# A change to a kernel

A Trainium2 kernel in raw Bass. Each change is traced through the code before it is run; then its result is given, and at the end why.

## The inputs

From the reference program:

~~~python
kernel_name = 'mk_xattn_ffn_d1_seqx_r8_3a9cbd'
~~~

The reference program's inputs, by name, type and shape:

~~~text
x: float32 [16, 64, 512]
ctx_4096: float32 [16, 64, 512]
L0_xattn_Wq: float32 [512, 4096]
L0_xattn_Wk: float32 [512, 1024]
L0_xattn_Wv: float32 [512, 1024]
L0_xattn_Wo: float32 [4096, 512]
L0_xattn_q_norm_w: float32 [128]
L0_xattn_k_norm_w: float32 [128]
L0_ffn_w_gate: float32 [1376, 512]
L0_ffn_w_up: float32 [1376, 512]
L0_ffn_w_down: float32 [512, 1376]
~~~

## The kernel

This version passes the check below. Parts that the changes do not touch are left out, as marked.

~~~python
from contextlib import ExitStack
import numpy as np
import concourse.bass as bass
from concourse import mybir
P = 128
TOK, HID = 1024, 512
TILES = TOK // P
KC = HID // P
GROUPS, HPG, HD = 8, 4, 128
NQ = 64
FF = 1376
FFC = -(-FF // P)
FFL = FF - (FFC - 1) * P
UNITS = GROUPS * TILES
LEAD = 6
ORDER = [(0, t) for t in range(LEAD)]
for i in range(TILES - LEAD):
    ORDER += [(1, i), (0, LEAD + i)]
ORDER += [(1, t) for t in range(TILES - LEAD, TILES)] + [(g, t) for g in range(2, GROUPS) for t in range(TILES)]
FIRST = [ORDER.index((g, 0)) for g in range(GROUPS)]
OPENING = ORDER.index((0, TILES - 1)) + 1
WK, WQ, WO = KC * HD, KC * HPG * HD, HPG * HID
WG = 2 * WK + WQ + WO
QCOL, OCOL = 2 * WK, 2 * WK + WQ
MAT_K, MAT_V, MAT_Q, MAT_O = range(4)
PIECES = ((0, 512, MAT_K), (512, 512, MAT_V),
          (1024, 704, MAT_Q), (1728, 672, MAT_Q), (2400, 672, MAT_Q),
          (3072, 704, MAT_O), (3776, 672, MAT_O), (4448, 672, MAT_O))
NP = len(PIECES)
PARTS = (((0, 2), (2, 5), (5, 8)), ((0, 5), (5, 8))) + (((0, 8),),) * (GROUPS - 2)
MATS = (((0, 2), (2, 3), (3, 4)), ((0, 3), (3, 4))) + (((0, 4),),) * (GROUPS - 2)
CHAINS = [(g, part) for g in range(GROUPS) for part in range(len(PARTS[g]))]
FPAD = 11 * 512
GSTRIDE = FPAD // KC
TCH = 704
TURNS = 3 * FPAD // TCH
GUN = 344
CTX_SETS = ((0, 1), (1, 2), (2, 4), (4, 6), (6, 8))
CTX_UNITS = (2, 4)
K_EPS = [(0, 0, 1), (0, 1, 2), (0, 2, 4), (0, 4, 6), (1, 0, 6), (0, 6, 8), (1, 6, 8)] + [(g, 0, TILES) for g in range(2, GROUPS)]
O_INV = [(0, 0, 4), (0, 4, 6), (0, 6, 8)] + [(g, 0, TILES) for g in range(1, GROUPS)]
A_FIRST = OPENING
T_FIRST = A_FIRST + TURNS + 2
LAST_PARTS = (range(0, 5), range(5, FFC))
X_FIRST = UNITS - 4
H_ON_DVE = (0, TILES - 2, TILES - 1)
# ... lines 47 to 50 left out
ALU = mybir.AluOpType
ACT = mybir.ActivationFunctionType
AX = mybir.AxisListType
LIFT = 2.0 ** 13
MAGIC = 1.5 * 2.0 ** 23
LN_EPS, RMS_EPS, Q_EPS = 1e-5, 1e-6, 1e-5
EXPONENT = 0x7F800000
SQRT_BITS = 190 << 23
TOP, LAT = 2.0 ** 14, 2.0 ** 10
V_DROP = 2.0 ** -13
NORM_MIN = 1e-20
EPS_ROOT = (HD * RMS_EPS) ** 0.5 / LIFT
H_DEQS = (slice(10, 11), slice(13, 14))
X_MAX, X_SCALE, X_INV, X_DEQ, X_DEQ_G, X_DEQ_U = slice(0, 1), slice(1, 2), slice(3, 4), slice(4, 6), slice(4, 5), slice(5, 6)
H_MAX, H_SCALE, H_INV, H_MAX_A, H_MAX_B = (slice(i, i + 1) for i in (6, 7, 9, 11, 12))
def abs_in_unit(n):
    return [n - A_FIRST] if 0 <= n - A_FIRST < TURNS else []
def turns_of(n):
    return [n - T_FIRST] if 0 <= n - T_FIRST < TURNS else []
def tile_at(n):
    return ORDER[n][1] if n < UNITS and ORDER[n][0] == 0 else None
def step_of(table, n):
    g, t = ORDER[n]
    return next(i for i, (h, a, b) in enumerate(table) if h == g and a <= t < b) + 1
def stats_in(n):
    g, j = n // TILES + 1, n % TILES
    if g == 1:
        return [(0, 5), (0, 6), (0, 7)] if n == 0 else \
            [(1, i) for i in {1: (0, 1, 2), 2: (3, 4), 4: (5,), 5: (6, 7)}.get(j, ())]
    return [(g, i) for i in {0: (0, 1), 1: (2, 3), 2: (4, 5), 3: (6, 7)}.get(j, ()) if g < GROUPS]
def splits_in(n):
    g, j = n // TILES + 1, n % TILES
    if n in (2, 3):
        return [(0, i) for i in ((5, 6), (7,))[n - 2]]
    if n <= TILES:
        return [(1, i) for i in {4: (0, 1), 5: (2, 3, 4), 7: (5, 6), 8: (7,)}.get(n, ())]
    now = [(g - 1, i) for i in {0: (6,), 1: (7,)}.get(j, ()) if g > 2]
    return now + [(g, i) for i in {5: (0, 1), 6: (2, 3), 7: (4, 5)}.get(j, ()) if g < GROUPS]
def chain_in(n):
    g, j = n // TILES + 1, n % TILES
    if n < TILES:
        return {1: (0, 2), 3: (1, 0), 6: (1, 1)}.get(n)
    return (g, 0) if g < GROUPS and j == 4 else None
def chain_no(g, part):
    return CHAINS.index((g, part))
def pieces_of(g, part):
    return PARTS[g][part]
def mats(g, part):
    return MATS[g][part]
def build(nc, x, ctx_t, w_attn, norm_w, w_ffn, out):
    es = ExitStack()
    with es:
        def sb(name, shape, dt, stack=es):
            return stack.enter_context(nc.sbuf_tensor(name, shape, dt))
        def sem(name):
            return es.enter_context(nc.semaphore(name))
# ... lines 107 to 119 left out
        wait_carrier = sb("wait_carrier", [P, 1], F32)
        ln_stat = sb("ln_stat", [P, 2, 6], F32)
        ln_mv = sb("ln_mv", [P, 2, 2], F32)
        ln_r = sb("ln_r", [P, 2, 4], F32)
        asum = sb("asum", [P, TURNS], F32)
        fstat = sb("fstat", [P, 16], F32)
        fsum, wsc, winv = fstat[:, 0:3], fstat[:, 4:7], fstat[:, 8:11]
        xn = sb("xn", [P, 2, HID], F32)
        fq = sb("fq", [P, 2, 16], F32)
        magic_col = sb("magic_col", [P, 1], F32)
        kvt = sb("kvt", [P, 2, KC, TILES, 2 * P], F16)
        ws = sb("ws", [P, 2, 2, WG], F16)
        early = ExitStack()
        ctx_raw = sb("ctx_raw", [P, TILES, HID], F32, early)
        f_raw = sb("f_raw", [P, 2, TCH], F32, early)
        w_junk = sb("w_junk", [P, 3, TCH], BF16, early)
        c_junk = sb("c_junk", [P, 2, HID], BF16, early)
        xs = sb("xs", [P, 2, 2, HID], F16, early)
        early.close()
# ... lines 139 to 141 left out
        hid = sb("hid", [P, 2, FF], F32)
        hq = sb("hq", [P, 2, FFC * P], BF16)
        hqt = sb("hqt", [P, 2, FFC, P], BF16)
# ... lines 145 to 197 left out
        def bank(name):
            return es.enter_context(nc.psum_tensor(name, [P, 512], F32))
        b_kv, b_q, b_s, b_pt, b_ot, b_o = (bank(f"b_{x}") for x in ("kv", "q", "s", "pt", "ot", "o"))
        b_up = es.enter_context(nc.psum_tensor("b_up", [P, 2, 512], F32))
# ... lines 202 to 206 left out
        b_wstats = (b_ot[:, 0:4],) + (b_up[:, 0, TILES:TILES + 4],) * (GROUPS - 1)
        def sems(names):
            return [sem(name) for name in names.split()]
        def row_of_sems(name, count):
            return [sem(f"{name}{i}") for i in range(count)]
# ... lines 212 to 237 left out
        t_scaled, t_clipped, t_done = sems("t_scaled t_clipped t_done")
        x_max_done, x_clipped, x_inv_done, x_deq_done, x_rounded, x_int_done, xqt_mm, xqt_done = sems(
            "x_max_done x_clipped x_inv_done x_deq_done x_rounded x_int_done xqt_mm xqt_done")
        gu_mm, silu_done, h_done, h_part_max = sems("gu_mm silu_done h_done h_part_max")
        h_max_done, h_clipped, h_inv_done, h_deq_done, h_rounded, h_int_done, hqt_mm, hqt_done = sems(
            "h_max_done h_clipped h_inv_done h_deq_done h_rounded h_int_done hqt_mm hqt_done")
        d_mm, res_done = sems("d_mm res_done")
        xqt_in, hqt_in = sems("xqt_in0 xqt_in1"), sems("hqt_in0 hqt_in1")
        pad_done, h_pool_done = sems("pad_done h_pool_done")
        def need(eng, s, count):
            if not isinstance(count, int) or count > 0:
                eng.wait_ge(s, count)
        def w_cols(g, lo, c0, width):
            return ws[:, g % 2, int(lo), c0:c0 + width]
        def w_loaded(g, i):
            c0, width, _ = PIECES[i]
            return (w_raw if g else w0_raw)[:, c0:c0 + width]
        def w_piece(g, lo, i):
            c0, width, _ = PIECES[i]
            return w_cols(g, lo, c0, width)
        def scale_of(i):
            m = PIECES[i][2]
            return w_s[:, m:m + 1]
        def scaled(g, i):
            part = next(p for p, (a, b) in enumerate(PARTS[g]) if a <= i < b)
            return chain_no(g, part) + 1
        def pair(t, c):
            return b_pairs[c % 2 if t == 0 else (4 * (t - 1) + c) % len(b_pairs)]
        def used_by(t, c):
            k = 4 * t + c
            return 0 if k == 6 else k - 1 if k < 6 else k - 2
        def ctx_set(t):
            return next(c for c, (a, b) in enumerate(CTX_SETS) if a <= t < b)
        def tile_cols(rows, t):
            if isinstance(t, int):
                return rows[:, t * HID:(t + 1) * HID]
            return rows[:, bass.ds(t * HID, HID)]
        def ctx_rows(lo, t):
            return (kvt[:, int(lo), :, t, 3 * NQ * b:3 * NQ * b + NQ] for b in range(2))
        def ctx_loaded(t):
            return (ctx_raw[:, t, :].rearrange("p (k b r) -> p k b r", k=KC, b=2)[:, :, b, :] for b in range(2))
        def lat_rows(t):
            return kvt[:, :, :, t, NQ:NQ + P].rearrange("p a k r -> p (a k) r")
        def kv_cols(lo, k, t, b):
            return kvt[:, int(lo), k, t, b * P:(b + 1) * P]
        def lat_cols(lo, k, t):
            return kvt[:, int(lo), k, t, NQ:NQ + P]
# ... lines 285 to 287 left out
            def load_w(g, i):
                c0, width, _ = PIECES[i]
                src = w_attn[g * P:(g + 1) * P, c0:c0 + width]
                if g >= 2:
                    sp.wait_ge(w_lo_done, (g - 1) * NP + i + 1)
                sp.dma_start(w_loaded(g, i), src).then_inc(w_in[i] if g else w0_in[i], 16)
            def load_ctx(t):
                sp.dma_start(ctx_raw[:, t, :], ctx_t[t]).then_inc(ctx_in[t], 16)
            def load_x(t):
                sp.dma_start(acc[:, t * HID:(t + 1) * HID], x[t * P:(t + 1) * P, :]).then_inc(x_in[t], 16)
            def load_abs(a):
                need(sp, abs_done, a - 1)
                sp.dma_start(f_raw[:, a % 2, :], w_ffn[:, a * TCH:(a + 1) * TCH]).then_inc(abs_in[a % 2], 16)
            def load_tern(t):
                if t < 2:
                    sp.wait_ge(abs_done, TURNS)
                else:
                    sp.wait_ge(t_clipped, t - 1)
                sp.dma_start(f_raw[:, t % 2, :], w_ffn[:, t * TCH:(t + 1) * TCH]).then_inc(tern_in[t % 2], 16)
            def turn_lat(t):
                sp.wait_ge(lat_hi_done, t + 1)
                sp.wait_ge(lat_lo_done, t + 1)
                sp.dma_start_transpose(lat_rows(t), xs[:, t % 2, :, :].rearrange("p a c -> p (a c)")).then_inc(lat_in[t % 2], 16)
            def turn_q(n):
                sp.wait_ge(qs_lo_done, n + 1)
                need(sp, s_mm, n)
                for b in range(2):
                    sp.dma_start_transpose(qt[:, b, :, :],
                                           qs[b * NQ:(b + 1) * NQ, :, :].rearrange("p a c -> p (a c)")).then_inc(qt_in, 16)
            def turn_k(n):
                sp.wait_ge(ks_lo_done, n + 1)
                need(sp, s_mm, n - 1)
                sp.dma_start_transpose(kt[:, n % 2, :, :], ks[:, :, :].rearrange("p a c -> p (a c)")).then_inc(kt_in[n % 2], 16)
            def turn_p(n):
                sp.wait_ge(ps_lo_done, n + 1)
                need(sp, pv_mm, n - 1)
                sp.dma_start_transpose(pt[:, n % 2, :, :, :].rearrange("p a i r -> p (a i) r"),
                                       ps[:, :, :].rearrange("p a c -> p (a c)")).then_inc(pt_in[n % 2], 16)
# ... lines 326 to 374 left out
            def store(t):
                sp.wait_ge(res_done, t + 1)
                sp.dma_start(out[t * P:(t + 1) * P, :], res[:, t % 2, :]).then_inc(out_done[t % 2], 16)
            def turn_x(t):
                sp.wait_ge(x_int_done, t + 1)
                sp.wait_ge(gu_mm, 4 * (t - 1))
                sp.dma_start_transpose(xqt[:, t % 2, :, :], xq[:, t % 2, :]).then_inc(xqt_in[t % 2], 16)
            def turn_h(t):
                if t in H_ON_DVE:
                    sp.wait_ge(h_int_done, H_ON_DVE.index(t) + 1)
                else:
                    sp.wait_ge(h_pool_done, t)
                need(sp, d_mm, t - 1)
                sp.dma_start_transpose(hqt[:, t % 2, :, :], hq[:, t % 2, :]).then_inc(hqt_in[t % 2], 16)
# ... lines 389 to 410 left out
            def ln_power(t, i):
                pool.wait_ge(aggr_done, t + 1)
                pool.tensor_scalar(ln_r[:, i, 0:1], ln_mv[:, i, 1:2], LN_EPS, LAT ** -2, ALU.add, ALU.mult).then_inc(var_done, 1)
                pool.wait_ge(var_done, t + 1)
                pool.tensor_tensor(ln_r[:, i, 1:2], ln_r[:, i, 0:1], half[:, 0:1], ALU.pow).then_inc(ln_done, 1)
            def low_lat(t):
                pool.wait_ge(lat_hi_done, t + 1)
                pool.tensor_tensor(xs[:, t % 2, 1, :], xn[:, t % 2, :], xs[:, t % 2, 0, :], ALU.subtract).then_inc(lat_lo_done, 1)
# ... lines 419 to 438 left out
            def k_power(n):
                g, t = ORDER[n]
                pool.wait_ge(k_eps_done, step_of(K_EPS, n))
                pool.wait_ge(k_sq_done, n + 1)
                pool.tensor_tensor(k_v[:, :], k_ss[:, :], k_eps[:, g % 2, t, :], ALU.add).then_inc(k_sum_done, 1)
                pool.wait_ge(k_sum_done, n + 1)
                need(pool, kn_done, 2 * n)
                pool.tensor_tensor(k_r[:, :], k_v[:, :], half[:, 0:2], ALU.pow).then_inc(k_r_done, 1)
            def q_power(n):
                g = ORDER[n][0]
                if n == FIRST[g]:
                    pool.wait_ge(q_eps_done, g + 1)
                pool.wait_ge(q_sq_done, n + 1)
                pool.tensor_tensor(q_v[:, :], q_ss[:, :], q_eps[:, g % 2, :], ALU.add).then_inc(q_sum_done, 1)
                pool.wait_ge(q_sum_done, n + 1)
                need(pool, qn_done, n)
                pool.tensor_tensor(q_r[:, :], q_v[:, :], half[:, :], ALU.pow).then_inc(q_r_done, 1)
            def low_k(n):
                pool.wait_ge(ks_hi_done, n + 1)
                pool.tensor_tensor(ks[:, 1, :], kn[:, :, :].rearrange("p b d -> p (b d)"), ks[:, 0, :],
                                   ALU.subtract).then_inc(ks_lo_done, 1)
            def low_q(n):
                pool.wait_ge(qs_hi_done, n + 1)
                pool.tensor_tensor(qs[:, 1, :], qn[:, :, :].rearrange("p h d -> p (h d)"), qs[:, 0, :],
                                   ALU.subtract).then_inc(qs_lo_done, 1)
            def low_p(n):
                pool.wait_ge(ps_hi_done, n + 1)
                pool.tensor_tensor(ps[:, 1, :], prob[:, :, :].rearrange("p i k -> p (i k)"), ps[:, 0, :],
                                   ALU.subtract).then_inc(ps_lo_done, 1)
# ... lines 468 to 500 left out
            def int_h(t, i):
                pool.wait_ge(h_rounded, t + 1)
                if t >= 2:
                    pool.wait_ge(hqt_in[i], 16 * (t // 2))
                pool.tensor_tensor(hq[:, i, 0:FF], hid[:, i, :], magic_col[:, :].to_broadcast([P, FF]), ALU.subtract).then_inc(h_pool_done, 1)
# ... lines 506 to 513 left out
        def _(act):
# ... lines 515 to 525 left out
            def split_w(g, i):
                act.wait_ge(w_s_done, scaled(g, i))
                act.activation(w_piece(g, False, i), w_loaded(g, i), ACT.Copy, scale=scale_of(i)).then_inc(w_hi_done, 1)
            def c_squares(t):
                act.wait_ge(ctx_in[t], 16)
                need(act, c_sq_done, t - 1)
                act.activation(c_junk[:, t % 2, :], ctx_raw[:, t, :], ACT.Square, accum_out=c_ss[:, t:t + 1]).then_inc(c_sq_done, 1)
            def split_ctx(t):
                act.wait_ge(c_s_done, ctx_set(t) + 1)
                for dst, src in zip(ctx_rows(False, t), ctx_loaded(t)):
                    act.activation(dst, src, ACT.Copy, scale=c_s[:, t:t + 1]).then_inc(ctx_hi_done, 1)
            def split_lat(t):
                act.wait_ge(xn_done, t + 1)
                if t >= 2:
                    act.wait_ge(lat_in[t % 2], 16 * (t // 2))
                act.activation(xs[:, t % 2, 0, :], xn[:, t % 2, :], ACT.Copy).then_inc(lat_hi_done, 1)
            def tern(t):
                act.wait_ge(tern_in[t % 2], 16 * (t // 2 + 1))
                act.wait_ge(wsc_done, 2)
                m = t * TCH // FPAD
                act.activation(f_raw[:, t % 2, :], f_raw[:, t % 2, :], ACT.Identity, scale=winv[:, m:m + 1],
                               bias=magic_col[:, :]).then_inc(t_scaled, 1)
            def abs_sums(a):
                act.wait_ge(abs_in[a % 2], 16 * (a // 2 + 1))
                act.activation(f_raw[:, a % 2, :], f_raw[:, a % 2, :], ACT.Abs,
                               accum_out=asum[:, a:a + 1]).then_inc(abs_done, 1)
# ... lines 552 to 566 left out
            def high_ot(n):
                act.wait_ge(pv_mm, n + 1)
                act.activation(ot[:, 0, :], b_ot[:, :], ACT.Copy, scale=1.0 / TOP).then_inc(ot_hi_done, 1)
            def exps(n):
                act.wait_ge(neg_done, n + 1)
                need(act, ps_lo_done, n)
                for i in range(4):
                    e = act.activation(prob[:, i, :], b_s[:, i * P:(i + 1) * P], ACT.Exp,
                                       bias=s_neg[:, i:i + 1], scale=s_scale, accum_out=p_sum[:, i:i + 1])
                e.then_inc(exp_done, 1)
            def squares_q(n):
                act.wait_ge(q_mm, n + 1)
                need(act, q_sum_done, n)
                for h in range(HPG):
                    i = act.activation(sq_junk[:, 2 + h, :], b_qs[n % 2][:, h * HD:(h + 1) * HD], ACT.Square,
                                       scale=1.0 / LIFT, accum_out=q_ss[:, h:h + 1])
                i.then_inc(q_sq_done, 1)
# ... lines 584 to 605 left out
            def x_norm(t, i):
                act.wait_ge(ln_done, t + (TILES + 1))
                act.activation(xn[:, i, :], tile_cols(acc, t), ACT.Identity, scale=ln_r[:, i, 1:2],
                               bias=ln_r[:, i, 3:4]).then_inc(xn_done, 1)
            def round_x(t, i):
                act.wait_ge(x_inv_done, t + 1)
                act.activation(xn[:, i, :], xn[:, i, :], ACT.Identity, scale=fq[:, i, X_INV],
                               bias=magic_col[:, :]).then_inc(x_rounded, 1)
            def copy_xqt(t, i):
                act.wait_ge(xqt_mm, t + 1)
                act.activation(xqt[:, i, :, :].rearrange("p k r -> p (k r)"), b_xqt, ACT.Copy).then_inc(xqt_done, 1)
            def silu(t, i, c):
                act.wait_ge(gu_mm, 4 * t + (c + 1))
                if c == 0:
                    act.wait_ge(x_deq_done, t + 1)
                if 4 * t + c >= 2:
                    act.wait_ge(h_done, 4 * t + (c - 1))
                act.activation(gated[:, c % 2, :], pair(t, c)[0][:, 0:GUN], ACT.Silu,
                               scale=fq[:, i, X_DEQ_G]).then_inc(silu_done, 1)
            def round_h(t, i):
                act.wait_ge(h_inv_done, t + 1)
                act.activation(hid[:, i, :], hid[:, i, :], ACT.Identity, scale=fq[:, i, H_INV],
                               bias=magic_col[:, :]).then_inc(h_rounded, 1)
            def last_round_h():
                act.wait_ge(h_inv_done, TILES)
                for chunks in LAST_PARTS:
                    cols = slice(chunks[0] * P, min((chunks[-1] + 1) * P, FF))
                    act.activation(hid[:, 1, cols], hid[:, 1, cols], ACT.Identity, scale=fq[:, 1, H_INV],
                                   bias=magic_col[:, :]).then_inc(h_rounded, 1)
            def last_copy_hqt():
                last = hqt[:, 1, :, :].rearrange("p c r -> p (c r)")
                b = LAST_PARTS[1]
                act.wait_ge(hqt_mm, 1)
                act.activation(last[:, 0:b[0] * P], b_pt[:, 0:b[0] * P // 2].bitcast(BF16), ACT.Copy).then_inc(hqt_done, 1)
                act.wait_ge(hqt_mm, 2)
                full = len(b) - 1
                act.activation(last[:, b[0] * P:b[-1] * P], b_ot[:, 0:full * P // 2].bitcast(BF16), ACT.Copy)
                act.activation(last[0:FFL, b[-1] * P:FFC * P], b_ot[0:FFL, full * P // 2:(full + 1) * P // 2].bitcast(BF16),
                               ACT.Copy).then_inc(hqt_done, 1)
            def ff_step(t, i):
                if t < TILES:
                    silu(t, i, 0)
                if t + 1 < TILES:
                    round_x(t + 1, 1 - i)
                if t < TILES:
                    silu(t, i, 1)
                    round_h(t - 1, 1 - i)
                    silu(t, i, 2)
                if t + 2 < TILES:
                    x_norm(t + 2, i)
                if t < TILES:
                    silu(t, i, 3)
                if t == TILES:
                    last_round_h()
                    last_copy_hqt()
            def x_work(n):
                for i in range(2):
                    if n == X_FIRST + i + 1:
                        x_norm(i, i)
                    elif n == X_FIRST + i + 3:
                        round_x(i, i)
            def x_work(n):
                for i in range(2):
                    if n == X_FIRST + i + 1:
                        x_norm(i, i)
                    elif n == X_FIRST + i + 3:
                        round_x(i, i)
# ... lines 673 to 704 left out
                for a in abs_in_unit(n):
                    abs_sums(a)
                for t in turns_of(n):
                    tern(t)
            high_ot(UNITS - 4)
            copy_xqt(0, 0)
            exps(UNITS - 2)
            silu(0, 0, 0)
            silu(0, 0, 1)
            high_ot(UNITS - 3)
            silu(0, 0, 2)
            exps(UNITS - 1)
            round_x(1, 1)
            high_ot(UNITS - 2)
            silu(0, 0, 3)
            copy_xqt(1, 1)
            x_norm(2, 0)
            high_ot(UNITS - 1)
            ff_step(1, 1)
            for t in range(2, TILES + 2):
                ff_step(t, t % 2)
        @block.vector
        def _(dve):
            def split_w(g, i):
                dve.wait_ge(w_hi_done, g * NP + i + 1)
                dve.scalar_tensor_tensor(out=w_piece(g, True, i), in0=w_loaded(g, i), scalar=scale_of(i),
                                         in1=w_piece(g, False, i), op0=ALU.mult, op1=ALU.subtract).then_inc(w_lo_done, 1)
            def split_ctx(t):
                dve.wait_ge(ctx_hi_done, 2 * t + 2)
                for dst, src, hi in zip(ctx_rows(True, t), ctx_loaded(t), ctx_rows(False, t)):
                    i = dve.scalar_tensor_tensor(out=dst, in0=src, scalar=c_s[:, t:t + 1], in1=hi,
                                                 op0=ALU.mult, op1=ALU.subtract)
                i.then_inc(ctx_lo_done, 1)
            def ln_stats(t, i, src):
                dve.bn_stats(ln_stat[:, i, :], src).then_inc(stats_done, 1)
                dve.wait_ge(stats_done, t + 1)
                dve.tensor_copy(wait_carrier[:, :], ones[:, 0:1])
                dve.bn_aggr(ln_mv[:, i, :], ln_stat[:, i, :]).then_inc(aggr_done, 1)
            def lat_stats(t):
                dve.wait_ge(x_in[t], 16)
                ln_stats(t, t % 2, acc[:, t * HID:(t + 1) * HID])
            def norm_lat(t):
                dve.wait_ge(ln_done, t + 1)
                need(dve, lat_lo_done, t - 1)
                dve.tensor_scalar(xn[:, t % 2, :], acc[:, t * HID:(t + 1) * HID], ln_mv[:, t % 2, 0:1], ln_r[:, t % 2, 1:2],
                                  ALU.subtract, ALU.mult).then_inc(xn_done, 1)
            def w_sums(g, part):
                a, b = pieces_of(g, part)
                dve.wait_ge(w_sq_done, g * NP + b)
                need(dve, w_stat_mm, chain_no(g, part))
                dve.tensor_copy(w_sum[:, a:b], w_ss[:, a:b]).then_inc(w_sum_done, 1)
            def w_norms(g, part):
                a, b = mats(g, part)
                dve.wait_ge(w_stat_mm, chain_no(g, part) + 1)
                dve.tensor_scalar(w_norm[:, a:b], b_wstats[g][:, a:b], 2.0 * TOP ** -2, NORM_MIN, ALU.mult, ALU.max).then_inc(w_norm_done, 1)
            def w_scales(g, part):
                a, b = mats(g, part)
                dve.wait_ge(w_norm_done, chain_no(g, part) + 1)
                dve.tensor_scalar(w_half[:, a:b], w_norm[:, a:b].bitcast(I32), 1, EXPONENT,
                                  ALU.logical_shift_right, ALU.bitwise_and).then_inc(w_half_done, 1)
                dve.wait_ge(w_half_done, chain_no(g, part) + 1)
                dve.tensor_scalar(w_s[:, a:b].bitcast(I32), w_half[:, a:b], -1, SQRT_BITS,
                                  ALU.mult, ALU.add).then_inc(w_s_done, 1)
            def w_epsilons(g, part):
                a, b = mats(g, part)
                dve.wait_ge(w_s_done, chain_no(g, part) + 1)
                dve.tensor_scalar(w_se[:, g % 2, a:b], w_s[:, a:b], EPS_ROOT, None, ALU.mult).then_inc(w_inv_done, 1)
                dve.reciprocal(w_si[:, g % 2, a:b], w_s[:, a:b]).then_inc(w_inv_done, 1)
                dve.wait_ge(w_inv_done, 2 * chain_no(g, part) + 2)
            def q_epsilons(g):
                dve.tensor_scalar(q_eps[:, g % 2, :], lat_sq[:, :], w_se[:, g % 2, MAT_Q:MAT_Q + 1], w_se[:, g % 2, MAT_Q:MAT_Q + 1],
                                  ALU.mult, ALU.mult).then_inc(q_eps_done, 1)
            def k_epsilons(g, a, b):
                dve.tensor_scalar(k_eps[:, g % 2, a:b, :], row_sq[:, a:b, :], w_se[:, g % 2, MAT_K:MAT_K + 1], w_se[:, g % 2, MAT_K:MAT_K + 1],
                                  ALU.mult, ALU.mult).then_inc(k_eps_done, 1)
            def o_scales(g, a, b):
                dve.tensor_scalar(o_inv[:, g % 2, a:b], m_inv[:, a:b], w_si[:, g % 2, MAT_V:MAT_V + 1], w_si[:, g % 2, MAT_O:MAT_O + 1],
                                  ALU.mult, ALU.mult).then_inc(o_inv_done, 1)
            def c_sums(c):
                a, b = CTX_SETS[c]
                dve.wait_ge(c_sq_done, b)
                dve.tensor_copy(c_sum[:, a:b], c_ss[:, a:b]).then_inc(c_sum_done, 1)
            def c_norms(c):
                a, b = CTX_SETS[c]
                dve.wait_ge(c_stat_mm, c + 1)
                dve.tensor_scalar(c_norm[:, a:b], b_cstat[:, a:b], 2.0 * TOP ** -2, NORM_MIN, ALU.mult, ALU.max).then_inc(c_norm_done, 1)
            def c_scales(c):
                a, b = CTX_SETS[c]
                dve.wait_ge(c_norm_done, c + 1)
                dve.tensor_scalar(c_half[:, a:b], c_norm[:, a:b].bitcast(I32), 1, EXPONENT,
                                  ALU.logical_shift_right, ALU.bitwise_and).then_inc(c_half_done, 1)
                dve.wait_ge(c_half_done, c + 1)
                dve.tensor_scalar(c_s[:, a:b].bitcast(I32), c_half[:, a:b], -1, SQRT_BITS,
                                  ALU.mult, ALU.add).then_inc(c_s_done, 1)
            def c_rows(c):
                a, b = CTX_SETS[c]
                dve.wait_ge(mask_done, 2)
                dve.wait_ge(c_s_done, c + 1)
                for t in range(a, b):
                    dve.scalar_tensor_tensor(out=row_s[:, t, :], in0=of_ctx[:, :], scalar=c_s[:, t:t + 1], in1=of_lat[:, :],
                                             op0=ALU.mult, op1=ALU.add).then_inc(row_s_done, 1)
                dve.wait_ge(row_s_done, b)
                dve.reciprocal(row_si[:, a:b, :], row_s[:, a:b, :]).then_inc(row_si_done, 1)
            def c_least(c):
                a, b = CTX_SETS[c]
                dve.wait_ge(least_done, c + 1)
                dve.reciprocal(m_inv[:, a:b], least[:, a:b]).then_inc(m_inv_done, 1)
# ... lines 812 to 820 left out
            def row_max(n):
                dve.wait_ge(s_mm, n + 1)
                dve.tensor_reduce(s_max[:, :], b_s[:, :].rearrange("p (i k) -> p i k", i=4), AX.X, ALU.max).then_inc(max_done, 1)
                dve.wait_ge(max_done, n + 1)
                dve.tensor_scalar(s_neg[:, :], s_max[:, :], s_scale, -1.0, ALU.mult, ALU.mult).then_inc(neg_done, 1)
# ... lines 826 to 837 left out
            def low_v(n):
                t = ORDER[n][1]
                for b in range(2):
                    i = dve.scalar_tensor_tensor(out=v_lo[:, n % 4, b, :], in0=b_kvs[n % 2][:, (2 * b + 1) * HD:(2 * b + 2) * HD],
                                                 scalar=v_s[:, t, b:b + 1], in1=v_hi[:, n % 4, b, :],
                                                 op0=ALU.mult, op1=ALU.subtract)
                i.then_inc(v_lo_done, 1)
            def low_ot(n):
                dve.wait_ge(ot_hi_done, n + 1)
                dve.scalar_tensor_tensor(out=ot[:, 1, :], in0=b_ot[:, :], scalar=1.0 / TOP, in1=ot[:, 0, :],
                                         op0=ALU.mult, op1=ALU.subtract).then_inc(ot_lo_done, 1)
            def normalise(n):
                dve.wait_ge(exp_done, n + 1)
                dve.reciprocal(p_inv[:, :], p_sum[:, :]).then_inc(inv_done, 1)
                dve.wait_ge(inv_done, n + 1)
                dve.scalar_tensor_tensor(out=prob[:, :, :], in0=prob[:, :, :], scalar=TOP,
                                         in1=p_inv[:, :].rearrange("p (i o) -> p i o", o=1).to_broadcast([P, 4, P]),
                                         op0=ALU.mult, op1=ALU.mult).then_inc(pn_done, 1)
                dve.wait_ge(pn_done, n + 1)
                if n >= 1:
                    dve.wait_ge(pt_in[(n - 1) % 2], 16 * ((n - 1) // 2 + 1))
                dve.tensor_copy(ps[:, 0, :], prob[:, :, :].rearrange("p i k -> p (i k)")).then_inc(ps_hi_done, 1)
            def add_out(n):
                dve.wait_ge(o_mm, n + 1)
                dve.wait_ge(o_inv_done, step_of(O_INV, n))
                g, t = ORDER[n]
                dve.scalar_tensor_tensor(out=acc[:, t * HID:(t + 1) * HID], in0=b_o[:, :], scalar=o_inv[:, g % 2, t:t + 1],
                                         in1=acc[:, t * HID:(t + 1) * HID], op0=ALU.mult, op1=ALU.add).then_inc(acc_done, 1)
# ... lines 866 to 879 left out
            dve.wait_ge(lat_hi_done, 1)
            dve.tensor_tensor(xs[:, 0, 1, :], xn[:, 0, :], xs[:, 0, 0, :], ALU.subtract).then_inc(lat_lo_done, 1)
            w_norms(0, 0)
            w_scales(0, 0)
# ... lines 884 to 897 left out
            dve.wait_ge(nw_step, 1)
            dve.tensor_reduce(wmax, wprod, AX.X, ALU.max, apply_absolute_value=True).then_inc(nw_step, 1)
            w_norms(0, 1)
            w_scales(0, 1)
# ... lines 902 to 908 left out
            dve.wait_ge(nw_step, 2)
            dve.tensor_scalar(wmax_g, wmax, 1e-30, None, ALU.max).then_inc(nw_step, 1)
            split_w(0, 3)
            dve.wait_ge(nw_step, 3)
            dve.reciprocal(wmax_inv, wmax_g).then_inc(nw_step, 1)
            dve.tensor_scalar(s_scale, wmax_g, HD ** 0.5 / LIFT ** 2, None, ALU.mult).then_inc(nw_step, 1)
            dve.wait_ge(nw_step, 5)
            dve.tensor_scalar(wrow[:, :], wprod, wmax_inv, None, ALU.mult).then_inc(nw_done, 1)
            split_w(0, 4)
            c_rows(1)
# ... lines 919 to 933 left out
            def sums():
                dve.wait_ge(abs_done, TURNS)
                dve.tensor_reduce(fsum, asum[:, :].rearrange("p (w c) -> p w c", w=3), AX.X, ALU.add).then_inc(fsum_done, 1)
            def scales():
                dve.wait_ge(fsum_mm, 1)
                dve.tensor_scalar(wsc, b_fsum, 1.0 / (HID * FF), Q_EPS, ALU.mult, ALU.max).then_inc(wsc_done, 1)
                dve.wait_ge(wsc_done, 1)
                dve.reciprocal(winv, wsc).then_inc(wsc_done, 1)
            def tern(t):
                dve.wait_ge(t_scaled, t + 1)
                dve.tensor_scalar(w_tern[:, t * TCH:(t + 1) * TCH], f_raw[:, t % 2, :], MAGIC, 1.0,
                                  ALU.subtract, ALU.min).then_inc(t_clipped, 1)
                dve.wait_ge(t_clipped, t + 1)
                dve.tensor_scalar(w_tern[:, t * TCH:(t + 1) * TCH], w_tern[:, t * TCH:(t + 1) * TCH], -1.0, None,
                                  ALU.max).then_inc(t_done, 1)
            def x_stats(t, i):
                if t <= 3:
                    dve.wait_ge(acc_done, UNITS - TILES + t + 1)
                dve.bn_stats(ln_stat[:, i, :], tile_cols(acc, t)).then_inc(stats_done, 1)
            def x_aggr(t, i):
                dve.wait_ge(stats_done, t + (TILES + 1))
                dve.tensor_copy(wait_carrier[:, :], ones[:, 0:1])
                dve.bn_aggr(ln_mv[:, i, :], ln_stat[:, i, :]).then_inc(aggr_done, 1)
            def x_max(t, i):
                dve.wait_ge(xn_done, t + (TILES + 1))
                dve.tensor_reduce(fq[:, i, X_MAX], xn[:, i, :], AX.X, ALU.max, apply_absolute_value=True).then_inc(x_max_done, 1)
            def x_clip(t, i):
                dve.wait_ge(x_max_done, t + 1)
                dve.tensor_scalar(fq[:, i, X_SCALE], fq[:, i, X_MAX], Q_EPS, 1.0 / 127.0, ALU.max, ALU.mult).then_inc(x_clipped, 1)
            def x_scale(t, i):
                dve.wait_ge(x_clipped, t + 1)
                dve.reciprocal(fq[:, i, X_INV], fq[:, i, X_SCALE]).then_inc(x_inv_done, 1)
                dve.tensor_scalar(fq[:, i, X_DEQ], wsc[:, 0:2], fq[:, i, X_SCALE], None, ALU.mult).then_inc(x_deq_done, 1)
            def int_x(t, i):
                dve.wait_ge(x_rounded, t + 1)
                dve.tensor_scalar(xq[:, i, :], xn[:, i, :], MAGIC, None, ALU.subtract).then_inc(x_int_done, 1)
            def gate_up(t, i, c):
                dve.wait_ge(silu_done, 4 * t + (c + 1))
                if c == 0:
                    need(dve, h_pool_done, t - 2)
                dve.scalar_tensor_tensor(out=hid[:, i, c * GUN:(c + 1) * GUN], in0=pair(t, c)[1][:, 0:GUN],
                                         scalar=fq[:, i, X_DEQ_U], in1=gated[:, c % 2, :],
                                         op0=ALU.mult, op1=ALU.mult).then_inc(h_done, 1)
            def h_max_of(t, i):
                dve.wait_ge(h_done, 4 * t + 4)
                dve.tensor_reduce(fq[:, i, H_MAX], hid[:, i, :], AX.X, ALU.max, apply_absolute_value=True).then_inc(h_max_done, 1)
            def last_max(part):
                cols = (slice(0, 2 * GUN), slice(2 * GUN, FF))[part]
                dve.wait_ge(h_done, 4 * TILES - 2 + 2 * part)
                dve.tensor_reduce(fq[:, 1, (H_MAX_A, H_MAX_B)[part]], hid[:, 1, cols], AX.X, ALU.max,
                                  apply_absolute_value=True).then_inc(h_part_max, 1)
                if part == 1:
                    dve.wait_ge(h_part_max, 2)
                    dve.tensor_tensor(fq[:, 1, H_MAX], fq[:, 1, H_MAX_A], fq[:, 1, H_MAX_B], ALU.max).then_inc(h_max_done, 1)
            def h_scale(t, i):
                dve.wait_ge(h_max_done, t + 1)
                dve.tensor_scalar(fq[:, i, H_SCALE], fq[:, i, H_MAX], Q_EPS, 1.0 / 127.0, ALU.max, ALU.mult).then_inc(h_clipped, 1)
                dve.wait_ge(h_clipped, t + 1)
                dve.reciprocal(fq[:, i, H_INV], fq[:, i, H_SCALE]).then_inc(h_inv_done, 1)
                dve.tensor_scalar(fq[:, i, H_DEQS[t // 2 % 2]], fq[:, i, H_SCALE], wsc[:, 2:3], None, ALU.mult).then_inc(h_deq_done, 1)
            def int_h(t, i):
                dve.wait_ge(h_rounded, t + 1)
                dve.tensor_scalar(hq[:, i, 0:FF], hid[:, i, :], MAGIC, None, ALU.subtract).then_inc(h_int_done, 1)
            def last_int_h():
                for part, chunks in enumerate(LAST_PARTS):
                    cols = slice(chunks[0] * P, min((chunks[-1] + 1) * P, FF))
                    dve.wait_ge(h_rounded, TILES + part)
                    dve.tensor_scalar(hq[:, 1, cols], hid[:, 1, cols], MAGIC, None, ALU.subtract).then_inc(h_int_done, 1)
            def result(t, i):
                dve.wait_ge(d_mm, t + 1)
                dve.wait_ge(h_deq_done, t + 1)
                if t >= 2:
                    dve.wait_ge(out_done[i], 8 * (t - i))
                dve.scalar_tensor_tensor(out=res[:, i, :], in0=b_o[:, :], scalar=fq[:, i, H_DEQS[t // 2 % 2]], in1=tile_cols(acc, t),
                                         op0=ALU.mult, op1=ALU.add).then_inc(res_done, 1)
            def ff_step(t, i):
                if t + 1 < TILES:
                    x_clip(t + 1, 1 - i)
                if t + 2 < TILES:
                    x_stats(t + 2, i)
                if t + 1 < TILES:
                    x_scale(t + 1, 1 - i)
                if t + 2 < TILES:
                    x_aggr(t + 2, i)
                if t == 2:
                    gate_up(t, i, 0)
                if t < TILES:
                    h_max_of(t - 1, 1 - i)
                elif t == TILES:
                    last_max(1)
                if t <= TILES:
                    h_scale(t - 1, 1 - i)
                if 2 < t < TILES:
                    gate_up(t, i, 0)
                if t >= 3:
                    result(t - 3, 1 - i)
                if t + 1 < TILES:
                    int_x(t + 1, 1 - i)
                if t < TILES:
                    gate_up(t, i, 1)
                if t == TILES - 1:
                    last_max(0)
                if t < TILES and t - 1 in H_ON_DVE:
                    int_h(t - 1, 1 - i)
                elif t == TILES:
                    last_int_h()
                if t < TILES:
                    gate_up(t, i, 2)
                if t + 2 < TILES:
                    x_max(t + 2, i)
                if t < TILES:
                    gate_up(t, i, 3)
            def x_work(n):
                for i in range(2):
                    stage = n - X_FIRST - i
                    if stage == 0:
                        x_stats(i, i)
                        x_aggr(i, i)
# ... lines 1052 to 1145 left out
            x_scale(1, 1)
            gate_up(0, 0, 0)
            add_out(UNITS - 4)
            gate_up(0, 0, 1)
            x_stats(2, 0)
            low_ot(UNITS - 3)
            x_aggr(2, 0)
            gate_up(0, 0, 2)
            row_max(UNITS - 1)
            x_stats(3, 1)
            add_out(UNITS - 3)
            x_aggr(3, 1)
            normalise(UNITS - 1)
            int_x(1, 1)
            low_ot(UNITS - 2)
            gate_up(0, 0, 3)
            h_max_of(0, 0)
            add_out(UNITS - 2)
            h_scale(0, 0)
            x_max(2, 0)
            low_ot(UNITS - 1)
            x_clip(2, 0)
            gate_up(1, 1, 0)
            x_scale(2, 0)
            gate_up(1, 1, 1)
            int_x(2, 0)
            int_h(0, 0)
            add_out(UNITS - 1)
            gate_up(1, 1, 2)
            gate_up(1, 1, 3)
            x_max(3, 1)
            dve.memset(hq[:, :, FF:FFC * P], 0.0).then_inc(pad_done, 1)
            dve.wait_ge(acc_done, UNITS)
            for t in range(2, TILES + 3):
                ff_step(t, t % 2)
        @block.tensor
        def _(pe):
            def parts(dst, hi, lo, rhi, rlo, first, last):
                pe.matmul(dst, hi, rhi, start=first, stop=False)
                pe.matmul(dst, hi, rlo, start=False, stop=False)
                return pe.matmul(dst, lo, rhi, start=False, stop=last)
            def transpose_x(t, i):
                pe.wait_ge(x_int_done, t + 1)
                for k in range(KC):
                    m = pe.transpose(b_xqt[:, k * P:(k + 1) * P], xq[:, i, k * P:(k + 1) * P], ident_bf[:, :])
                m.then_inc(xqt_mm, 1)
# ... lines 1192 to 1202 left out
            def c_stat(c):
                a, b = CTX_SETS[c]
                pe.wait_ge(c_sum_done, c + 1)
                need(pe, c_norm_done, c)
                pe.matmul(b_cstat[:, a:b], ones_bf[:, :], c_sum[:, a:b], start=True, stop=True).then_inc(c_stat_mm, 1)
            def keep_running(count):
                for _ in range(count):
                    pe.matmul(b_o[:, 0:P], ones[:, :], ones[:, :], start=True, stop=True)
# ... lines 1211 to 1240 left out
            def pv(n):
                pe.wait_ge(pt_in[n % 2], 16 * (n // 2 + 1))
                need(pe, ot_lo_done, n)
                for b in range(2):
                    hi, lo = (pt[:, n % 2, half, 2 * b:2 * b + 2, :].rearrange("p i r -> p (i r)") for half in range(2))
                    i = parts(b_ot[:, :].rearrange("p (h b t) -> p h b t", h=HPG, b=2)[:, :, b, :], v_hi[:, n % 4, b, :], v_lo[:, n % 4, b, :],
                              hi, lo, True, True)
                i.then_inc(pv_mm, 1)
# ... lines 1249 to 1274 left out
            for n in range(UNITS):
# ... lines 1276 to 1306 left out
                if n >= 3:
                    pv(n - 3)
            def gate_up(t, i, c):
                if c == 0 and t < 2:
                    pe.wait_ge(xqt_done, t + 1)
                elif c == 0:
                    pe.wait_ge(xqt_in[i], 8 * t - 8 * i)
                need(pe, h_done, used_by(t, c))
                for w, b in enumerate(pair(t, c)):
                    for k in range(KC):
                        at = w * FPAD + k * GSTRIDE + c * GUN
                        m = pe.matmul(b[:, 0:GUN], xqt[:, i, k, :], w_tern[:, at:at + GUN],
                                      start=(k == 0), stop=(k == KC - 1))
                m.then_inc(gu_mm, 1)
            def last_transpose_h():
                for part, chunks in enumerate(LAST_PARTS):
                    pe.wait_ge(h_int_done, len(H_ON_DVE) + part)
                    for c in chunks:
                        w = P if c < FFC - 1 else FFL
                        at = (c - chunks[0]) * P
                        b = (b_pt, b_ot)[part][:, :].bitcast(BF16)
                        m = pe.transpose(b[0:w, at:at + P], hq[:, 1, c * P:c * P + w], ident_bf[:, :])
                    m.then_inc(hqt_mm, 1)
            def down(t, i):
                last = t == TILES - 1
                if last:
                    pe.wait_ge(hqt_done, 1)
                else:
                    pe.wait_ge(hqt_in[i], 8 * t - 8 * i + 16)
                need(pe, res_done, t)
                for c in range(FFC):
                    if last and c == LAST_PARTS[1][0]:
                        pe.wait_ge(hqt_done, 2)
                    w = P if c < FFC - 1 else FFL
                    at = 2 * FPAD + c * HID
                    m = pe.matmul(b_o[:, :], hqt[0:w, i, c, :], w_tern[0:w, at:at + HID],
                                  start=(c == 0), stop=(c == FFC - 1))
                m.then_inc(d_mm, 1)
            def ff_step(t, i):
                if t < TILES:
                    for c in range(4):
                        gate_up(t, i, c)
                if t >= 2:
                    down(t - 2, i)
                if t == TILES:
                    last_transpose_h()
# ... lines 1353 to 1379 left out
def kernel(**inputs):
# ... lines 1381 to 1391 left out
    def up_like(w):
        t = w.reshape(FF, KC, P).transpose(2, 1, 0)
        return np.pad(t, ((0, 0), (0, 0), (0, GSTRIDE - FF))).reshape(P, FPAD)
# ... lines 1395 to 1399 left out
    for name, v in (("x", x), ("ctx_t", ctx_t), ("w_attn", w_attn), ("norm_w", norm_w), ("w_ffn", w_ffn)):
        arrays[name] = np.ascontiguousarray(v)
        aps.append(nc.dram_tensor(name, v.shape, mybir.dt.from_np(v.dtype), kind="ExternalInput").ap())
    aps.append(nc.dram_tensor("y", (TOK, HID), F32, kind="ExternalOutput").ap())
# ... lines 1404 to 1407 left out
~~~

## The check

Each version is built for the chip and then run in the instruction-level simulator with its race detector on. The run must end, and the outputs must be finite and agree with the reference within bounds. A version can fail by a data race, a semaphore race, a deadlock, NaN or inf, wrong values, a read of memory that it has not written, or a refusal by the build. The simulator fills memory that was never written with NaN and refuses most reads of bytes that still belong to an earlier tile.

## Change 1, to the kernel above

~~~diff
--- before.py
+++ after.py
@@ -62,7 +62,7 @@
 EPS_ROOT = (HD * RMS_EPS) ** 0.5 / LIFT
 H_DEQS = (slice(10, 11), slice(13, 14))
 X_MAX, X_SCALE, X_INV, X_DEQ, X_DEQ_G, X_DEQ_U = slice(0, 1), slice(1, 2), slice(3, 4), slice(4, 6), slice(4, 5), slice(5, 6)
-H_MAX, H_SCALE, H_INV, H_MAX_A, H_MAX_B = (slice(i, i + 1) for i in (6, 7, 9, 11, 12))
+H_MAX, H_SCALE, H_INV = (slice(i, i + 1) for i in (6, 7, 9))
 def abs_in_unit(n):
     return [n - A_FIRST] if 0 <= n - A_FIRST < TURNS else []
 def turns_of(n):
@@ -126,6 +126,7 @@
         fsum, wsc, winv = fstat[:, 0:3], fstat[:, 4:7], fstat[:, 8:11]
         xn = sb("xn", [P, 2, HID], F32)
         fq = sb("fq", [P, 2, 16], F32)
+        h_max_parts = sb("h_max_parts", [P, 3], F32)
         magic_col = sb("magic_col", [P, 1], F32)
         kvt = sb("kvt", [P, 2, KC, TILES, 2 * P], F16)
         ws = sb("ws", [P, 2, 2, WG], F16)
@@ -244,6 +245,7 @@
         d_mm, res_done = sems("d_mm res_done")
         xqt_in, hqt_in = sems("xqt_in0 xqt_in1"), sems("hqt_in0 hqt_in1")
         pad_done, h_pool_done = sems("pad_done h_pool_done")
+        h_last_rounded, hqt_last = sems("h_last_rounded hqt_last")
         def need(eng, s, count):
             if not isinstance(count, int) or count > 0:
                 eng.wait_ge(s, count)
@@ -628,28 +630,26 @@
                                bias=magic_col[:, :]).then_inc(h_rounded, 1)
             def last_round_h():
                 act.wait_ge(h_inv_done, TILES)
-                for chunks in LAST_PARTS:
-                    cols = slice(chunks[0] * P, min((chunks[-1] + 1) * P, FF))
-                    act.activation(hid[:, 1, cols], hid[:, 1, cols], ACT.Identity, scale=fq[:, 1, H_INV],
-                                   bias=magic_col[:, :]).then_inc(h_rounded, 1)
+                cols = slice(0, LAST_PARTS[1][0] * P)
+                act.activation(hid[:, 1, cols], hid[:, 1, cols], ACT.Identity, scale=fq[:, 1, H_INV],
+                               bias=magic_col[:, :]).then_inc(h_rounded, 1)
             def last_copy_hqt():
                 last = hqt[:, 1, :, :].rearrange("p c r -> p (c r)")
                 b = LAST_PARTS[1]
                 act.wait_ge(hqt_mm, 1)
                 act.activation(last[:, 0:b[0] * P], b_pt[:, 0:b[0] * P // 2].bitcast(BF16), ACT.Copy).then_inc(hqt_done, 1)
-                act.wait_ge(hqt_mm, 2)
-                full = len(b) - 1
-                act.activation(last[:, b[0] * P:b[-1] * P], b_ot[:, 0:full * P // 2].bitcast(BF16), ACT.Copy)
-                act.activation(last[0:FFL, b[-1] * P:FFC * P], b_ot[0:FFL, full * P // 2:(full + 1) * P // 2].bitcast(BF16),
-                               ACT.Copy).then_inc(hqt_done, 1)
             def ff_step(t, i):
+                if t == TILES - 1:
+                    round_h(t - 1, 1 - i)
                 if t < TILES:
                     silu(t, i, 0)
                 if t + 1 < TILES:
                     round_x(t + 1, 1 - i)
                 if t < TILES:
                     silu(t, i, 1)
+                if t < TILES - 1:
                     round_h(t - 1, 1 - i)
+                if t < TILES:
                     silu(t, i, 2)
                 if t + 2 < TILES:
                     x_norm(t + 2, i)
@@ -711,10 +711,10 @@
             exps(UNITS - 2)
             silu(0, 0, 0)
             silu(0, 0, 1)
+            round_x(1, 1)
             high_ot(UNITS - 3)
             silu(0, 0, 2)
             exps(UNITS - 1)
-            round_x(1, 1)
             high_ot(UNITS - 2)
             silu(0, 0, 3)
             copy_xqt(1, 1)
@@ -978,13 +978,13 @@
                 dve.wait_ge(h_done, 4 * t + 4)
                 dve.tensor_reduce(fq[:, i, H_MAX], hid[:, i, :], AX.X, ALU.max, apply_absolute_value=True).then_inc(h_max_done, 1)
             def last_max(part):
-                cols = (slice(0, 2 * GUN), slice(2 * GUN, FF))[part]
-                dve.wait_ge(h_done, 4 * TILES - 2 + 2 * part)
-                dve.tensor_reduce(fq[:, 1, (H_MAX_A, H_MAX_B)[part]], hid[:, 1, cols], AX.X, ALU.max,
+                first, end = ((0, 2), (2, 3), (3, 4))[part]
+                dve.wait_ge(h_done, 4 * TILES - 4 + end)
+                dve.tensor_reduce(h_max_parts[:, part:part + 1], hid[:, 1, first * GUN:end * GUN], AX.X, ALU.max,
                                   apply_absolute_value=True).then_inc(h_part_max, 1)
-                if part == 1:
-                    dve.wait_ge(h_part_max, 2)
-                    dve.tensor_tensor(fq[:, 1, H_MAX], fq[:, 1, H_MAX_A], fq[:, 1, H_MAX_B], ALU.max).then_inc(h_max_done, 1)
+                if part == 2:
+                    dve.wait_ge(h_part_max, 3)
+                    dve.tensor_reduce(fq[:, 1, H_MAX], h_max_parts[:, :], AX.X, ALU.max).then_inc(h_max_done, 1)
             def h_scale(t, i):
                 dve.wait_ge(h_max_done, t + 1)
                 dve.tensor_scalar(fq[:, i, H_SCALE], fq[:, i, H_MAX], Q_EPS, 1.0 / 127.0, ALU.max, ALU.mult).then_inc(h_clipped, 1)
@@ -995,10 +995,21 @@
                 dve.wait_ge(h_rounded, t + 1)
                 dve.tensor_scalar(hq[:, i, 0:FF], hid[:, i, :], MAGIC, None, ALU.subtract).then_inc(h_int_done, 1)
             def last_int_h():
-                for part, chunks in enumerate(LAST_PARTS):
-                    cols = slice(chunks[0] * P, min((chunks[-1] + 1) * P, FF))
-                    dve.wait_ge(h_rounded, TILES + part)
-                    dve.tensor_scalar(hq[:, 1, cols], hid[:, 1, cols], MAGIC, None, ALU.subtract).then_inc(h_int_done, 1)
+                at = LAST_PARTS[1][0] * P
+                dve.wait_ge(h_inv_done, TILES)
+                dve.tensor_scalar(hid[:, 1, at:FF], hid[:, 1, at:FF], fq[:, 1, H_INV], MAGIC, ALU.mult, ALU.add).then_inc(h_last_rounded, 1)
+                dve.wait_ge(h_rounded, TILES)
+                dve.tensor_scalar(hq[:, 1, 0:at], hid[:, 1, 0:at], MAGIC, None, ALU.subtract).then_inc(h_int_done, 1)
+                dve.wait_ge(h_last_rounded, 1)
+                dve.tensor_scalar(hq[:, 1, at:FF], hid[:, 1, at:FF], MAGIC, None, ALU.subtract).then_inc(h_int_done, 1)
+            def last_copy_hqt():
+                last = hqt[:, 1, :, :].rearrange("p c r -> p (c r)")
+                b = LAST_PARTS[1]
+                full = len(b) - 1
+                dve.wait_ge(hqt_mm, 2)
+                dve.tensor_copy(last[:, b[0] * P:b[-1] * P], b_ot[:, 0:full * P // 2].bitcast(BF16))
+                dve.tensor_copy(last[0:FFL, b[-1] * P:FFC * P],
+                                b_ot[0:FFL, full * P // 2:(full + 1) * P // 2].bitcast(BF16)).then_inc(hqt_last, 1)
             def result(t, i):
                 dve.wait_ge(d_mm, t + 1)
                 dve.wait_ge(h_deq_done, t + 1)
@@ -1015,30 +1026,38 @@
                     x_scale(t + 1, 1 - i)
                 if t + 2 < TILES:
                     x_aggr(t + 2, i)
+                if t < TILES - 1:
+                    gate_up(t, i, 0)
                 if t == 2:
-                    gate_up(t, i, 0)
+                    int_x(t + 1, 1 - i)
                 if t < TILES:
                     h_max_of(t - 1, 1 - i)
                 elif t == TILES:
-                    last_max(1)
+                    last_max(2)
+                if 2 < t < TILES - 1:
+                    int_x(t + 1, 1 - i)
                 if t <= TILES:
                     h_scale(t - 1, 1 - i)
-                if 2 < t < TILES:
+                if t == TILES - 1:
+                    result(t - 3, 1 - i)
+                    int_h(t - 1, 1 - i)
                     gate_up(t, i, 0)
-                if t >= 3:
+                if t == TILES:
+                    last_int_h()
+                if t >= 3 and t != TILES - 1:
                     result(t - 3, 1 - i)
-                if t + 1 < TILES:
-                    int_x(t + 1, 1 - i)
+                if t == TILES:
+                    last_copy_hqt()
                 if t < TILES:
                     gate_up(t, i, 1)
                 if t == TILES - 1:
                     last_max(0)
-                if t < TILES and t - 1 in H_ON_DVE:
+                if t < TILES - 1 and t - 1 in H_ON_DVE:
                     int_h(t - 1, 1 - i)
-                elif t == TILES:
-                    last_int_h()
                 if t < TILES:
                     gate_up(t, i, 2)
+                if t == TILES - 1:
+                    last_max(1)
                 if t + 2 < TILES:
                     x_max(t + 2, i)
                 if t < TILES:
@@ -1152,12 +1171,13 @@
             x_aggr(2, 0)
             gate_up(0, 0, 2)
             row_max(UNITS - 1)
+            int_x(1, 1)
             x_stats(3, 1)
             add_out(UNITS - 3)
             x_aggr(3, 1)
             normalise(UNITS - 1)
-            int_x(1, 1)
             low_ot(UNITS - 2)
+            dve.memset(hq[:, :, FF:FFC * P], 0.0).then_inc(pad_done, 1)
             gate_up(0, 0, 3)
             h_max_of(0, 0)
             add_out(UNITS - 2)
@@ -1174,7 +1194,6 @@
             gate_up(1, 1, 2)
             gate_up(1, 1, 3)
             x_max(3, 1)
-            dve.memset(hq[:, :, FF:FFC * P], 0.0).then_inc(pad_done, 1)
             dve.wait_ge(acc_done, UNITS)
             for t in range(2, TILES + 3):
                 ff_step(t, t % 2)
@@ -1336,7 +1355,7 @@
                 need(pe, res_done, t)
                 for c in range(FFC):
                     if last and c == LAST_PARTS[1][0]:
-                        pe.wait_ge(hqt_done, 2)
+                        pe.wait_ge(hqt_last, 1)
                     w = P if c < FFC - 1 else FFL
                     at = 2 * FPAD + c * HID
                     m = pe.matmul(b_o[:, :], hqt[0:w, i, c, :], w_tern[0:w, at:at + HID],
~~~

### Trace

1. The diff, hunk by hunk.
- `H_MAX_A, H_MAX_B` leave `fq`; `h_max_parts` [P, 3] F32 is added (12 bytes a partition), with semaphores `h_last_rounded` and `hqt_last`.
- ACT `last_round_h` rounds only `hid[:, 1, 0:640]`; ACT `last_copy_hqt` keeps only the `b_pt` copy.
- ACT `ff_step`: `round_h(6)` goes ahead of `silu(7, 1, 0)`; `round_x(1, 1)` moves before `high_ot(UNITS - 3)`.
- DVE `last_max` has three parts; `last_int_h` also rounds columns 640:1376; a DVE `last_copy_hqt` copies from `b_ot`.
- DVE `ff_step` reorders `gate_up`, `int_x`, `result`, `int_h`, `last_int_h`.
- DVE tail: `int_x(1, 1)` and the `hq` pad memset move earlier.
- PE `down(7)` waits `hqt_last` 1 in place of `hqt_done` 2.

2. `last_max`. Parts (0,2), (2,3), (3,4) wait `h_done` 30, 31, 32, which are 4*8-4+end. Their gate_ups c=1, c=2, c=3 precede them in DVE order. Columns 0:688, 688:1032, 1032:1376 cover FF = 1376. `wait_ge(h_part_max, 3)` precedes the reduction of all three columns, so no stale or unwritten column is read. `h_max_done` still reaches 8, which `h_scale(7)` needs.

3. ACT and DVE opening moves. `round_x(1, 1)` waits `x_inv_done` 2. DVE issues `x_scale(1, 1)` before `gate_up(0, 0, 0)`, and `silu(0, 0, 1)` needs no `h_done`. ACT `exps(UNITS - 2)` and `high_ot(UNITS - 4)` still come first. `int_x(1, 1)` waits `x_rounded` 2 after `row_max(63)`; `exps(63)` has its `neg_done` by then. No cycle arises in the printed lines. `silu(0, 0, 2)` needs `h_done` 1, given by `gate_up(0, 0, 0)`.

4. The pad memset. `hq` may overlay the early buffers; exact placement depends on left-out lines. The memset now follows `low_ot(62)`, while `hid`, allocated beside it, is already written by `gate_up(0, 0, 0)`. The last tern turn is unit 36+23 = 59, before this point. No printed line makes it unsafe.

5. DVE `ff_step(2, 0)`: `x_clip(3)`, `x_stats(4)`, `x_scale(3)`, `x_aggr(4)`, `gate_up(2,0,0)`, `int_x(3,1)`, `h_max_of(1,1)`, `h_scale(1,1)`. ACT runs `silu(2,0,0)`, `round_x(3,1)`, `silu(2,0,1)`, `round_h(1)`: every wait looks back to an issued producer. `int_x` overwrites `xq[:, 1]`, last read by the transposes of tile 1; PE consumed those through `xqt_done` 2, and `gu_mm` then `silu_done` carry that to DVE.

6. A middle trip, t=5: `gate_up(5,1,0)` waits `silu_done` 21 and `h_pool_done` 3, so Pool has finished reading `hid[:, 1]` of tile 3. `h_max_of(4,0)` waits `h_done` 20. `int_x(6,0)` writes `xq[:, 0]`; the DMA of tile 4 was waited by PE through `xqt_in[0]` and reaches DVE through `gate_up(4,...)`. `result(2,0)` waits `d_mm` 3, from PE step 4. This closes.

7. t=7, i=1: `h_max_of(6,0)`, `h_scale(6,0)`, `result(4,0)`, `int_h(6,0)`, `gate_up(7,1,0)`. Could ACT and DVE wait on each other? ACT's first instruction is `round_h(6)`, waiting `h_inv_done` 7 from `h_scale(6)`. `result(4)` waits `d_mm` 5, from PE step 6, whose `gate_up(6,0,3)` needs `h_done` 25, already given. No deadlock.

8. Is the `int_h(6)` write of `hq[:, 0]` ordered after the DMA of `turn_h(4)` that reads it? DVE `int_h` has no wait on `hqt_in`. But `result(4)` stands first, with `wait_ge(d_mm, 5)`, and PE `down(4, 0)` waited `hqt_in[0]` 48. The order is carried by `result`.

9. t=8, i=0: `last_max(2)`, `h_scale(7,1)`, `last_int_h()`, `result(5,1)`, `last_copy_hqt()`. Counts: `h_rounded` 8 comes from the single ACT rounding; `h_int_done` runs 1, 2, 3, 4, matching PE's waits for 3 and 4. The DVE in-place rounding is closed by `wait_ge(h_last_rounded, 1)`. ACT touches 0:640 and DVE 640:1376, so they are disjoint.

10. The same question for `hq[:, 1]`: `turn_h(5)` reads `hq[:, 1, :]` by DMA and raises `hqt_in[1]` to 48. `last_int_h` overwrites `hq[:, 1, 0:1376]`. Its waits are `h_inv_done` 8, `h_rounded` 8 and `h_last_rounded` 1. The first is DVE's own, the second is ACT `last_round_h`, whose only wait is `h_inv_done` 8. None concerns the DMA. Before the change, `result(5,1)` with `wait_ge(d_mm, 6)` preceded this write; now it follows.

11. Does another chain carry it? PE waits `hqt_in[1]` 48 only in `down(5,1)`, which in PE step 7 comes after `gate_up(7,1,3)`. DVE's newest knowledge of PE is `silu_done` 32 through `gu_mm` 32, before `down(5)`. Pool's `int_h(5)` waits `hqt_in[1]` 32, which is `turn_h(3)`; `h_pool_done` 5 shows only that Pool wrote the data. `result(4)` gives `d_mm` 5 and `out_done[0]` 32, neither of which covers it.

12. Could another SP DMA stand for it? `xqt_in[1]` 48 is `turn_x(7)`, but that can run before tile 5 is even rounded: in DVE step 6 `int_x(7)` precedes `h_scale(5)`. By the Trainium skill's "DMA: Bandwidth & Descriptors", completion is not FIFO per issuing engine in any case, and the full completion semaphore is the author's ordering. `turn_h(6)` waits `h_int_done` 2 and `d_mm` 5, and nothing before `last_int_h` observes it. SP's own call sequence is left out, yet the printed DVE waits read no SP semaphore that could cover `turn_h(5)`.

13. Remaining places. `last_copy_hqt` on DVE writes `hqt[:, 1]` after `result(5)`, so after `down(5)` read it. It waits `hqt_mm` 2; PE needs `res_done` 6 for `down(6)`, given by `result(5)`, then both transposes, so no deadlock. DVE reading `b_ot` as BF16 is legal in PSUM. PE waits `hqt_last` 1 before chunk 5, and row limit `FFL` = 96 matches the copy.

14. Weighing: counts, values and progress hold. The fault is the `hq[:, 1]` write in `last_int_h`, unordered with the `turn_h(5)` read since `result(5)` moved behind it. In time the DMA probably finishes well before, so values would likely be right, but a detector that follows semaphores should report a data race there. The doubt is whether it flags accesses that are far apart in time.

Verdict before the run: it fails with a data race (chance of passing: 24 in 100).

### Result

The version failed with a data race.

~~~text
RaceCondition: Single-core race (core 0)
WRITE(hq) without proper synchronization with prior op READ(hq) that updates hqt_in1 to 48, but this WRITE only waited on hqt_in1 >= 32. The prior op is SDMA packets on HWDGE queue of SP (qSPDynamicHW) engines 0,1,2,3,4,5,6,7,8,9,10,11,12,13,14,15 (#407 on engine 0).
Prior Instruction I-974 :  SP DmaTransposeAnt wait:S[d_mm]>=4 out=[dt.bfloat16@hqt_set+1408:[[2816, 128], [128, 11], [1, 128]]] in=[dt.bfloat16@hq_set+1408:[[2816, 128], [1, 1408]]] tile_src_rows=16 tile_src_cols=128  update:S[hqt_in1]+=16
Current Instruction I-7231 : DVE TensorScalarPtr wait:S[h_rounded]>=8 out=[dt.bfloat16@hq_set+1408:[[2816, 128], [1, 640]]] in=[dt.float32@hid_set+1376:[[2752, 128], [1, 640]], 12582912] op0=AluOpType.subtract reverse0=False op1=AluOpType.bypass reverse1=False apply_transpose=False is_tensor_scalar_addr=False is_scalar_tensor_tensor=False is_tensor_tensor_scan=False negate_second_output=False  update:S[h_int_done]++1
~~~

## Trying a fix

Step 10 found this fault. I-974 is `turn_h(5)`, with `d_mm` 4 and `hqt_in1` 48; I-7231 is the 0:640 write in `last_int_h`, knowing only 32. Waiting for 48 ahead of both `hq` writes keeps the change's order.

~~~diff
--- before.py
+++ after.py
@@ -999,4 +999,5 @@
                 dve.wait_ge(h_inv_done, TILES)
                 dve.tensor_scalar(hid[:, 1, at:FF], hid[:, 1, at:FF], fq[:, 1, H_INV], MAGIC, ALU.mult, ALU.add).then_inc(h_last_rounded, 1)
+                dve.wait_ge(hqt_in[1], 16 * ((TILES - 1) // 2))
                 dve.wait_ge(h_rounded, TILES)
                 dve.tensor_scalar(hq[:, 1, 0:at], hid[:, 1, 0:at], MAGIC, None, ALU.subtract).then_inc(h_int_done, 1)
~~~

The wait asks for 16 * 3 = 48, the total after tiles 1, 3 and 5, so the full read precedes both writes. `turn_h(5)` needs `h_pool_done` 5 and `d_mm` 4, neither of which rests on `last_int_h`, so no cycle appears in printed lines. SP's omitted call order is likely harmless, since `down(5)` needs the same transfer. The remaining risk is a second fault in the moved `last_copy_hqt`, whose printed waits look complete. Chance of passing: 90 in 100.

The patched version passed the check.

The pass confirms that the added wait closes the reported pair and that no second fault was hidden behind it in the simulator; the patched version was not run on a chip. It cures the fault and keeps `result(5, 1)` behind `last_int_h`. It gives up any overlap of both final `hq` writes with tile 5's transpose. The forecast's "likely harmless" guessed at SP's left-out order; the run met no deadlock.

## Why change 1 failed

A compute engine's write is ordered after a DMA's read of the same buffer once it comes after that DMA's full completion count, by the engine's own wait or through a chain of waits; the Trainium skill's page "DMA: Bandwidth & Descriptors" gives that ordering. Before the change, `result(5, 1)` carried it: `d_mm` 6 came from `down(5, 1)`, which had waited for 8*5 - 8 + 16. The hazard is real on a chip: a late transpose would read tile 7's integers as tile 5's.

The trace in hindsight. Step 10 decided it by setting the waits of `last_int_h` beside the moved `result(5, 1)`; steps 11 and 12 closed the other chains. Recounted and holding: `h_rounded` 7 + 1 = 8; `h_int_done` 2 before the last two; `used_by(6, 3)` = 27 - 2 = 25; tern turns end at unit 36 + 23 = 59. The result answers step 14's doubt for this pair: the detector reports it, though the message prints no times. It also settles step 12's reservation about the unprinted SP sequence, since nothing there supplied the missing order. Step 4 rested on left-out placement lines; the patched version keeps that memset move and passes.

To carry over. When a consumer such as `result` is moved behind a compute engine's write to a reused buffer, list the waits it carried and check that the write is still ordered after the last DMA that read that slot, by its own wait for the full completion count or through a chain that carries it.
